# A change to a kernel

A Trainium2 kernel in raw Bass. Each change is traced through the code before it is run; then its result is given, and at the end why.

## The inputs

From the reference program:

~~~python
kernel_name = 'mk_adj_ffn_d2_adj_256_032f1b'
~~~

The reference program's inputs, by name, type and shape:

~~~text
x: float32 [128, 64, 256]
adj: int32 [128, 64, 64]
L0_gnn_W: float32 [256, 256]
L0_gnn_a: float32 [512, 1]
L0_ffn_router_w: float32 [8, 256]
L0_ffn_w1: float32 [8, 256, 256]
L0_ffn_b1: float32 [8, 256]
L0_ffn_w2: float32 [8, 256, 256]
L0_ffn_b2: float32 [8, 256]
L1_gnn_W: float32 [256, 256]
L1_gnn_a: float32 [512, 1]
L1_ffn_Wg: float32 [256, 8]
L1_ffn_bg: float32 [8]
L1_ffn_bias: float32 [8]
L1_ffn_W1: float32 [8, 256, 512]
L1_ffn_b1: float32 [8, 512]
L1_ffn_W2: float32 [8, 512, 256]
L1_ffn_b2: float32 [8, 256]
~~~

## The kernel

This version passes the check below. Parts that the changes do not touch are left out, as marked.

~~~python
import concourse.bass as bass
from concourse import mybir
from contextlib import ExitStack
F32 = mybir.dt.float32
F16 = mybir.dt.float16
BF16 = mybir.dt.bfloat16
I16 = mybir.dt.int16
I32 = mybir.dt.int32
U32 = mybir.dt.uint32
U8 = mybir.dt.uint8
ALU = mybir.AluOpType
ACT = mybir.ActivationFunctionType
AX = mybir.AxisListType
P = 128
GRAPHS = 128
NODES = 64
D = 256
KC = D // P
TOKENS = GRAPHS * NODES
TILES = TOKENS // P
WA = D + 2
GT = 8
GROUPS = TILES // GT
E = 8
TOPK = 2
SLOT = 256
ST = SLOT // P
SU = 4
MIXED = E // 2
PHASES = (1, TOPK)
BIG = [TOKENS * TOPK // SLOT // n for n in PHASES]
RUN = [n + MIXED for n in BIG]
KEYS = [n + ST * MIXED for n in BIG]
SLOTS = [n * m for n, m in zip(PHASES, RUN)]
STILES = [n * ST for n in SLOTS]
TURN = (SU, 2 * SU)
TURNS = [(n - 2) // m for n, m in zip(BIG, TURN)]
SV = SU * ST
AHEAD_G = 12
ROW = 2 * D + TOPK
RING = 2 * SU
EARLY = 7
HID = (256, 512)
NEG_BIG = -9000000000000000.0
EPS = 1e-5
# ... lines 46 to 49 left out
BATCH = 16
# ... lines 51 to 53 left out
ROOT_GUESS = 0x5F3759DF
def at(n):
    return n + AHEAD
def build(nc, x_in, adj, W_gnn, a_gnn, router, gate_b, gate_bias, w1, b1, w2, b2, out):
    ctx = ExitStack()
    with ctx:
        def sb(name, shape, dt=F32):
            return ctx.enter_context(nc.sbuf_tensor(name, shape, dt))
        def sem(name):
            return ctx.enter_context(nc.semaphore(name))
# ... lines 64 to 71 stand in the diff
        out_rows = out.rearrange("b n d -> (b n) d")
        X = sb("X", [P, TILES * D])
        WREG = sb("WREG", [P, E * 8 * HID[1]], F16)
        ident = sb("ident", [P, P])
        ident16 = sb("ident16", [P, P], F16)
# ... lines 77 to 101 left out
        stats = sb("stats", [P, TILES * 6])
# ... lines 103 to 105 left out
        col = {n: cols[:, k * TILES:(k + 1) * TILES] for k, n in enumerate(names)}
        pos_both = sb("pos_both", [P, PAIRS], I32)
        pos_i = [pos_both[:, k * TILES:(k + 1) * TILES] for k in range(TOPK)]
        gates = cols[:, names.index("w1") * TILES:(names.index("w1") + TOPK) * TILES]
        gather_row = sb("gather_row", [P, max(STILES)], U32)
        scatter_row = sb("scatter_row", [P, max(STILES)], U32)
# ... lines 112 to 118 left out
        arena = sb("arena", [P, 9888])
        used = [0]
        def carve(n, start=None):
            if start is not None:
                used[0] = start
            a = arena[:, used[0]:used[0] + n]
            used[0] += n
            assert used[0] <= 9888
            return a
# ... lines 128 to 133 left out
        a_rows = carve(2 * 2 * D)
        junk = carve(D)
        stage_w = sb("stage_w", [P, 2048])
        adj_sb = [b2_bc[:, 512 * k:512 * (k + 1)].bitcast(I32) for k in range(2)]
# ... lines 138 to 144 stand in the diff
        lg, lg2, pf, onesd = (carve(512, 0 if k == 0 else None) for k in range(4))
        big_a, big_b = ([carve(512) for f in range(TOPK)] for k in range(2))
        eqm, sc, M1, M2 = (carve(256, 9 * 512 if k == 0 else None).bitcast(F16) for k in range(4))
        cmp_t = carve(max(n * m for n, m in zip(PHASES, KEYS)) * E)
        cmp_small = carve(TOPK * E * E)
        msum = carve(256).bitcast(F16)
        past = carve(TOPK * (max(KEYS) + E))
        tmp_i = [carve(PAIRS).bitcast(I32) for k in range(2)]
        assert used[0] <= tables_at
        lanes, blocks = carve(P, tables_at).bitcast(BF16), carve(max(STILES)).bitcast(BF16)
# ... lines 155 to 166 stand in the diff
        bank = [ctx.enter_context(nc.psum_tensor(f"bank{k}", [P, 512], F32)) for k in range(8)]
        go = sem("go")
        pool_tick = sem("pool_tick")
        const_pool = sem("const_pool")
        const_ready = sem("const_ready")
        gnn_in = sem2("gnn_in")
        small_in = sem("small_in")
        b2_in = sem("b2_in")
        setup_dve = sem("setup_dve")
        setup_mm = sem("setup_mm")
        x_loaded = [sem(f"x_loaded_{k}") for k in range(4)]
        adj_loaded = [sem(f"adj_loaded_{k}") for k in range(2)]
        x_stored, gates_stored = sem("x_stored"), sem("gates_stored")
        weights_loaded = [sem2(f"weights_loaded_{k}") for k in range(2)]
# ... lines 181 to 203 stand in the diff
                    if s is not None:
                        eng.sem_inc(s, AHEAD)
        def loop_wait(eng, s, value):
            eng.wait_ge(s, value)
            eng.wait_ge(go, 1)
        def yT_copied(eng, L, i, q):
            if q % 4 == 3:
                loop_wait(eng, yT_act[L], at(i * 2 + q // 4 + 1))
# ... lines 212 to 216 left out
            def mark(self, ins):
                ins.then_inc(self.s, 1)
                self.n += 1
                return self.n
            def wait(self, n=None):
                loop_wait(self.eng, self.s, self.base + (self.n if n is None else n))
# ... lines 223 to 230 left out
        def cut(a, start, n):
            return a[:, start:start + n] if isinstance(start, int) else a[:, bass.ds(start, n)]
# ... lines 233 to 239 left out
        def xs(t, n=1):
            return cut(X, t * D, n * D)
        def one(name, t, n=1):
            return cut(cols, names.index(name) * TILES + t, n)
# ... lines 244 to 265 left out
        def phase(s, L, more=0):
            return [(n // RUN[L], n % RUN[L]) for n in range(s, min(s + more, SLOTS[L]))]
        def all_slots(eng, L, table, per, ahead, slot, apart=()):
# ... lines 269 to 282 left out
        def rows_of():
            return token_rows.rearrange("(t p) c -> p t c", p=P)
# ... lines 285 to 298 left out
        def _(sp):
# ... lines 300 to 339 left out
            for L in range(2):
                F = HID[L]
# ... lines 342 to 367 left out
                sp.wait_ge(E_mm[L], at(GROUPS))
                sp.dma_start(b2_bc[:], b2[L].rearrange("(one e) d -> one (e d)", one=1).to_broadcast([P, E * D])).then_inc(b2_in, 16)
                with sp.Fori(0, TILES // 16) as i:
                    for h in range(4):
# ... lines 372 to 383 stand in the diff
                        fetch_weights(E // 2 + j // 2, j % 2)
# ... lines 385 to 391 stand in the diff
                j = s % RING
                sp.wait_ge(row_done[1], at(s + 1))
                for a in range(ST):
                    sp.dma_start(first_rows[(ST * s + a) * P:(ST * s + a + 1) * P, :],
                                 token_row(ST * j + a, 0, ROW)).then_inc(kept(s)[0], 16)
            for s in range(SLOTS[1] - RING, SLOTS[1]):
                sp.wait_ge(*written(s))
        @block.gpsimd
        def _(pool):
# ... lines 401 to 436 left out
            def inverse_root(g):
                v, r, u = (one(n, g * GT, GT) for n in ("var", "rstd", "ta"))
                pool.wait_ge(var_ready[0], at(g + 1))
                for k in range(3):
# ... lines 441 to 443 left out
                    ins = nc.gpsimd.tensor_tensor(r, r, u, ALU.mult)
# ... lines 445 to 448 left out
            for L in range(2):
                F = HID[L]
                def cut_weights(e, k):
# ... lines 452 to 457 left out
                    loop_wait(pool, scaled[L], at(e * 4 + 2 * k + 2))
                    nc.gpsimd.tensor_tensor(lo, stage, hi, ALU.subtract).then_inc(split_done[L], 1)
# ... lines 460 to 462 left out
                def diagonal(g):
                    pool.wait_ge(Wh_ev[L], at(GT * g + GT))
# ... lines 465 to 480 stand in the diff
                                       allow_small_or_imprecise_dtypes=True).then_inc(tables_ready[L], 1)
                def low_part(e, k):
                    stage, hi, lo = weight_parts(L, e, k)
                    pool.wait_ge(high_ready[L], at(e * 2 + k + 1))
                    nc.gpsimd.tensor_tensor(lo, stage, hi, ALU.subtract).then_inc(split_done[L], 1)
                if L == 0:
# ... lines 487 to 500 left out
                    cut_weights(GROUPS - 1, 0)
                    cut_weights(GROUPS - 1, 1)
                    pool.wait_ge(setup_dve, 2)
                    one_hot_rows()
# ... lines 505 to 512 stand in the diff
                            low_part((g - 3) // 2, (g - 3) % 2)
                    for g in range(GROUPS - 3, GROUPS):
# ... lines 515 to 517 left out
                with pool.Fori(0, TILES // 16) as i:
                    for q in range(8):
                        loop_wait(pool, hi_ready[L], at(i * 8 + q + 1))
                        nc.gpsimd.tensor_tensor(y16_4[:, 2 * q:2 * q + 2, D:2 * D], y32_4[:, 2 * (q % 4):2 * (q % 4) + 2, :],
                                                y16_4[:, 2 * q:2 * q + 2, 0:D], ALU.subtract).then_inc(yl_ready[L], 1)
# ... lines 523 to 534 stand in the diff
                    if s >= RING:
                        pool.wait_ge(*(kept if s - RING < RUN[1] else written)(s - RING))
                    for a in range(ST):
                        nc.gpsimd.indirect_dma_start(
                            out=token_row(ST * j + a, 0, ROW), out_offset=None, in_=first_rows if f else token_rows,
                            in_offset=bass.IndirectOffsetOnAxis(ap=gather_row[:, ST * s + a:ST * s + a + 1], axis=0)
                        ).then_inc(rows_in[j], 16)
                def fetch_early(s):
                    j = s - RUN[1]
                    for a in range(ST):
                        nc.gpsimd.indirect_dma_start(
                            out=token_row(ST * (RING + j) + a, 0, ROW), out_offset=None, in_=token_rows,
                            in_offset=bass.IndirectOffsetOnAxis(ap=early_row[:, ST * j + a:ST * j + a + 1], axis=0)
# ... lines 548 to 559 left out
                if L == 0:
                    for t in range(STILES[0]):
                        if t == 0:
                            for t_ in range(AHEAD_G):
                                gather(t_)
                        if t + AHEAD_G < STILES[0]:
# ... lines 566 to 572 stand in the diff
                    pool.wait_ge(slots_ready[1], at(2))
                    for s in range(R, R + EARLY):
                        fetch_early(s)
                    phase_written()
                    pool.wait_ge(slots_ready[1], at(3))
# ... lines 578 to 586 left out
        def _(pe):
# ... lines 588 to 596 left out
            def turn_x(L, n, q):
                if L == 0:
# ... lines 599 to 605 stand in the diff
                        last = nc.tensor.transpose(bank[q % 2][:, (2 * a + c) * P:(2 * a + c + 1) * P],
                                                   xs(n * GT + 2 * q + a)[:, c * P:(c + 1) * P], ident[:])
                last.then_inc(xT_mm[L], 1)
            def project(L, n, q):
                pe.wait_ge(xT_ev[L], at(4 * n + q + 1))
# ... lines 611 to 641 left out
            for L in range(2):
                F = HID[L]
# ... lines 644 to 742 left out
                for g in range(PAIRS // BATCH):
                    pe.wait_ge(hot_ready[L], at(g + 1))
                    f = g * BATCH // TILES if L else 0
                    nt = STILES[L] // PHASES[L]
# ... lines 747 to 753 left out
                def turn_over(s, u, i):
# ... lines 755 to 761 stand in the diff
                    else:
                        loop_wait(pe, rows_in[u % RING], i * (16 * ST) + 16 * ST * (u // RING + 1))
                        source = [token_row(ST * (u % RING) + a, 0, D).bitcast(F16) for a in range(ST)]
# ... lines 765 to 769 left out
                def hidden(s, u, e):
                    loop_wait(pe, T_ev[L], at(s + 1))
                    width = SLOT // len(e)
                    for fc in range(FC):
                        for a, ea in enumerate(e):
# ... lines 775 to 777 left out
                            for kc in range(KC):
                                for wh, yh in ((0, 0), (0, 1), (1, 0)):
                                    tb = ((u % 2) * 4 + yh * KC + kc) * SLOT + a * width
# ... lines 781 to 803 left out
                first = of_slots(pe, slot_block, L, phase(0, L, 2), 8 * F)
# ... lines 805 to 811 left out
        def _(act):
            credit(act, by_act)
            A = nc.scalar.activation
# ... lines 815 to 818 left out
            def scale_rows(L, n, j):
# ... lines 820 to 823 left out
                if L == 1 and t == 4:
                    act.wait_ge(rstd_ready[1], at(2))
                act.wait_ge(Wh_mm[L], at(t + 1))
                A(Wh[n % 2][:, j * WA:(j + 1) * WA], Wh_bank(t), ACT.Identity,
                  scale=one("rstd", t), bias=minus_one[:]).then_inc(Wh_ev[L], 1)
            def diagonal(L, n):
                act.wait_ge(Wh_ev[L], at(GT * n + GT))
                act.wait_ge(E_mm[L], at(n))
# ... lines 832 to 843 stand in the diff
            def copy_probs(L, g):
                act.wait_ge(PT_mm[L], at(g + 1))
                act.wait_ge(H_mm[L], at(4 * g))
                for r in range(2):
                    pr = slice(r * NODES, (r + 1) * NODES)
                    ins = A(probsT.rearrange("p (t c) -> p t c", t=GT)[pr, :, r * NODES:(r + 1) * NODES],
                            bank[5][pr, :].rearrange("p (t j) -> p t j", t=GT), ACT.Copy)
                ins.then_inc(PT_ev[L], 1)
            def exp_of_rows(L, g, q):
                act.wait_ge(H_mm[L], at(4 * g + q + 1))
                act.wait_ge(x_done[L], at(4 * g + q - 1))
                A(elu_e[q % 2], bank[6 + q % 2][:], ACT.Exp, bias=plus_one[:]).then_inc(elu_exp[L], 1)
            def high_part(L, e, k):
                stage, hi, _ = weight_parts(L, e, k)
                act.wait_ge(weights_loaded[k][L], e * 16 + 16)
                A(hi, stage, ACT.Copy, scale=WSCALE)
                A(stage, stage, ACT.Copy, scale=WSCALE).then_inc(high_ready[L], 1)
# ... lines 861 to 882 stand in the diff
                        copy_xT(L, n, 0)
# ... lines 884 to 902 left out
                    if n < GROUPS:
                        scale_rows(L, n, 6)
                        scale_rows(L, n, 7)
# ... lines 906 to 918 stand in the diff
                def normalise(i, q):
                    p = i * 4 + q
                    loop_wait(act, yl_ready[L], at(p - 3))
                    for a in range(2):
                        t = 2 * p + a
                        b = (2 * q + a) * D
                        ins = A(y32[:, b:b + D], xs(t), ACT.Identity, scale=one("rs2", t), bias=one("nm2", t))
                    ins.then_inc(y_ready[L], 1)
# ... lines 927 to 956 left out
                if L == 0:
                    with act.Fori(0, TILES // 8) as i:
                        for v in range(8):
                            t = i * 8 + v
                            ins = A(xs(t), xs(t), ACT.Identity, scale=one("rstd", t), bias=one("nm2", t))
                        ins.then_inc(x_plus_y[L], 1)
                def activate(s, u, e):
                    loop_wait(act, h_mm[L], at(s + 1))
                    loop_wait(act, h_split[L], at(s - 1))
                    base = L * E * HID[0] // P
                    width = SLOT // len(e)
                    for fc in range(FC):
                        for a, ea in enumerate(e):
                            h0, b0 = ((u % 2) * 4 + fc) * SLOT + a * width, (fc % 2) * SLOT + a * width
# ... lines 971 to 984 stand in the diff
                all_slots(act, L, slot_expert, 1, 2, slot)
        @block.vector
        def _(dve):
            credit(dve, by_dve)
            V = nc.vector
            ch = Chain(dve, own)
            tt, stt, ts = V.tensor_tensor, V.scalar_tensor_tensor, V.tensor_scalar
            stats3 = stats[:].rearrange("p (t s) -> p t s", s=6)
            def st(k):
                return stats3[:, :, k:k + 1].rearrange("p t one -> p (t one)")
            def router_setup():
                dve.wait_ge(const_ready, 3)
                dve.wait_ge(setup_mm, 3)
                ch.mark(V.tensor_copy(rt_sb[:, 0:KC * E], bank[4][:, 0:KC * E]))
                ch.wait()
                ch.mark(ts(rt_sb[:], rt_sb[:], WSCALE, None, ALU.mult))
                ch.wait()
                rt3 = rt_sb[:].rearrange("p (c e) -> p c e", e=E)
                rt16_3 = rt16[:].rearrange("p (c e) -> p c e", e=2 * E)
                ch.mark(V.tensor_copy(rt16_3[:, :, 0:E], rt3))
                ch.wait()
                tt(rt16_3[:, :, E:2 * E], rt3, rt16_3[:, :, 0:E], ALU.subtract).then_inc(setup_dve, 1)
            def centre_weights(L):
                dve.wait_ge(setup_mm, L + 1)
                for c in range(KC):
                    ch.mark(stt(wg(L, c, 0, D), bank[4][:, 0:D], -1.0 / D, wg(L, c, 0, D), ALU.mult, ALU.add))
                ch.wait()
                for c in range(KC):
                    for j in range(2):
                        ch.mark(stt(junk, wg(L, c, 0, D), 1.0, a_rows[:, (2 * L + j) * D:(2 * L + j + 1) * D], ALU.mult, ALU.mult,
                                    accum_out=wg(L, c, D + j, 1)))
                        ch.wait()
                dve.sem_inc(setup_dve, 1)
            ch.mark(V.memset(probsT, 0.0))
            centre_weights(0)
            def mean_var(L):
# ... lines 1021 to 1027 left out
                stt(col["var"], col["tc"], 1.0 / D, col["td"], ALU.mult, ALU.add).then_inc(var_ready[L], 1)
            def rstd_of(L, n, r, m):
                dve.wait_ge(sd_ready[L], at(n))
                ch.mark(V.reciprocal(col[r], col["sd"]))
                ch.wait()
                ch.mark(stt(col[m], col["mean"], -1.0, col[r], ALU.mult, ALU.mult))
# ... lines 1034 to 1080 stand in the diff
                    ch.wait()
                    ch.mark(stt(u, u, -0.5, v, ALU.mult, ALU.mult))
                    ch.wait()
                    ins = stt(r_, u, 1.5, r_, ALU.add, ALU.mult)
                    if k < 2:
                        ch.mark(ins)
                ins.then_inc(rstd_ready[1], 1)
# ... lines 1088 to 1109 left out
            def add_relu(L, g, q):
                t = g * GT + 2 * q
                dve.wait_ge(elu_exp[L], at(4 * g + q + 1))
                stt(xs(t, 2), bank[6 + q % 2][:], -1.0, xs(t, 2), ALU.max, ALU.add).then_inc(relu_added[L], 1)
            def add_exp(L, g, q):
                t = g * GT + 2 * q
                dve.wait_ge(elu_exp[L], at(4 * g + q + 1))
                dve.wait_ge(relu_added[L], at(4 * g + q + 1))
                stt(xs(t, 2), elu_e[q % 2], 1.0, xs(t, 2), ALU.min, ALU.add).then_inc(x_done[L], 1)
            def second_stats(L, g):
                dve.wait_ge(x_done[L], at(4 * g + 4))
                for t in range(g * GT, (g + 1) * GT):
                    bn(t)
            for L in range(2):
                F = HID[L]
                FC = F // P
                if L == 1:
# ... lines 1127 to 1140 stand in the diff
                    if L == 1 and g + 1 < GROUPS:
                        first_rstd((g + 1) * GT, GT)
# ... lines 1143 to 1184 stand in the diff
                mean_var(L)
                rstd_of(L, 1, "rs2", "nm2")
                if L == 0:
                    ch.mark(ts(col["rstd"], col["rs2"], 1.0, None, ALU.add))
                    ch.wait()
                V.memset(ex[:], 0.0).then_inc(rs2_ready[L], 1)
# ... lines 1191 to 1332 left out
                def gate_values(w1, w2):
                    dve.wait_ge(e2_ready[L], at(1))
                    ch.mark(ts(col["tc"], col["ta"], 1.0, None, ALU.add))
                    ch.wait()
                    ch.mark(V.reciprocal(w1, col["tc"]))
                    ch.wait()
                    return tt(w2, col["ta"], w1, ALU.mult)
                by_gate = gates[:].rearrange("p (t k) -> p k t", k=TOPK)
                dve.wait_ge(tables_ready[L], at(2))
                for g in range(PAIRS // BATCH):
                    f = g * BATCH // TILES if L else 0
                    nt = STILES[L] // PHASES[L]
# ... lines 1345 to 1347 left out
                    now = slice(g * BATCH, (g + 1) * BATCH)
# ... lines 1349 to 1357 left out
                    if L == 0:
                        ch.wait(here)
                        tt(lanes_g, lanes_g, per_pair(row_code[:, now].bitcast(BF16), P), ALU.mult).then_inc(hot_ready[L], 1)
                    elif f == 0:
                        ch.wait()
                        tt(blocks_g, blocks_g, codes_g, ALU.mult).then_inc(hot_ready[L], 1)
                    else:
                        ch.wait()
                        places_g = hot(block_hot[g % 2], wide)[:, :, nt:2 * nt, :]
                        first_place = place_code[:, g * BATCH - TILES:(g + 1) * BATCH - TILES]
# ... lines 1368 to 1374 stand in the diff
                small_to = adj_e
                ct = [cmp_t[0:1, f * keys * E:(f + 1) * keys * E].rearrange("p (s e) -> p s e", e=E) for f in range(ph)]
                cs = [cmp_small[0:1, f * E * E:(f + 1) * E * E].rearrange("p (s e) -> p s e", e=E) for f in range(ph)]
                to_slot, to_small = past[0:1, 0:ph * keys], past[0:1, TOPK * max(KEYS):TOPK * max(KEYS) + ph * E]
# ... lines 1379 to 1391 left out
                for f in range(ph):
                    ch.mark(V.tensor_reduce(to_small[:, f * E:(f + 1) * E], cs[f], AX.X, ALU.add))
                ch.wait()
                for f in range(ph):
                    ch.mark(tt(late[f], late[f], to_small[:, f * E:(f + 1) * E], ALU.add))
# ... lines 1397 to 1410 stand in the diff
                    ts(scatter_row[:, nt:2 * nt].bitcast(I32), codes[:, nt:2 * nt], 16, FIRST_CODE + TOKENS, ALU.arith_shift_right,
                       ALU.bitwise_xor).then_inc(slots_ready[L], 1)
                def copy_T(s, u):
                    loop_wait(dve, T_mm[L], at(s + 1))
                    loop_wait(dve, h_mm[L], at(s - 1))
                    V.tensor_copy(tT[:, (u % 2) * 4 * SLOT:(u % 2 + 1) * 4 * SLOT], bank[u % 2][:].bitcast(F16)).then_inc(T_ev[L], 1)
# ... lines 1417 to 1423 left out
                def copy_out(s, u, i, e):
# ... lines 1425 to 1428 left out
                    for a, ea in enumerate(e):
                        o0 = u % SU * ST * D + a * width
                        ins = stt(o_sb[:, o0:o0 + width].rearrange("p (a d) -> p a d", d=D),
# ... lines 1432 to 1484 left out
~~~

## The check

Each version is built for the chip and then run in the instruction-level simulator with its race detector on. The run must end, and the outputs must be finite and agree with the reference within bounds. A version can fail by a data race, a semaphore race, a deadlock, NaN or inf, wrong values, a read of memory that it has not written, or a refusal by the build. The simulator fills memory that was never written with NaN and refuses most reads of bytes that still belong to an earlier tile.

## Change 1, to the kernel above

~~~diff
--- before.py
+++ after.py
@@ -64,8 +64,8 @@
         def sem2(name):
             return [ctx.enter_context(nc.semaphore(f"{name}_{L}")) if single_layer.get(name, L) == L else None for L in range(2)]
         single_layer = {"pool_diag": 0, "pool_rstd": 0, "mask_ready": 0, "scaled": 0, "act_diag": 1, "rstd_ready": 1, "high_ready": 1, "x_plus_y": 0,
-                        "combined": 0, "gates_ready": 1, "row_done": 1, "low_mm": 1, "low_done": 1, "squares_done": 1, "mean_ready": 1}
-        table = nc.dram_tensor("split_tokens", (TOKENS, 2 * D), F16, kind="Internal").ap()
+                        "weighted": 0, "row_done": 1, "low_mm": 1, "low_done": 1}
+        table = nc.dram_tensor("split_tokens", (TOKENS, D + TOPK), F32, kind="Internal").ap()
         yslots = nc.dram_tensor("expert_outputs", (STILES[0] * P, D), F32, kind="Internal").ap()
         token_rows = nc.dram_tensor("token_rows", (TOKENS, ROW), F32, kind="Internal").ap()
         first_rows = nc.dram_tensor("first_rows", (RUN[1] * SLOT, ROW), F32, kind="Internal").ap()
@@ -138,7 +138,7 @@
         diag = b2_bc[:, 1024:1536]
         s1_up = b2_bc[:, 1536:1536 + GT]
         squared = [b2_bc[:, k * D:(k + 1) * D] for k in range(4)]
-        ring0 = WREG[:, 4 * 8 * HID[1]:].bitcast(F32)
+        chosen_by = [stats[:, k * STILES[0]:(k + 1) * STILES[0]] for k in range(TOPK)]
         y32 = carve(8 * D, 0)
         y16 = carve(16 * D).bitcast(F16)
         yT = carve(2 * 2 * D).bitcast(F16)
@@ -155,12 +155,16 @@
         lane_hot = [carve(P * BATCH // 2, 0 if h == 0 else None).bitcast(BF16) for h in range(2)]
         block_hot = [carve(max(STILES) * BATCH // 2).bitcast(BF16) for h in range(2)]
         assert used[0] <= 9 * 512
-        gat = carve(SV * D, 0).bitcast(F16)
+        gat = carve(SV * (D + TOPK), 0)
         tT = carve(2 * 2 * SLOT).bitcast(F16)
         hid = carve(2 * 4 * SLOT)
         hid_hi = carve(4 * SLOT).bitcast(F16)
         hid_lo = carve(4 * SLOT).bitcast(F16)
         o_sb = carve(SV * D)
+        picked = carve(SV)
+        part = carve(SV)
+        def gathered_row(u, start, n):
+            return gat[:, u * (D + TOPK) + start:u * (D + TOPK) + start + n]
         def token_row(k, start, n):
             return X[:, k * ROW + start:k * ROW + start + n]
         assert (RING + EARLY) * ST * ROW <= TILES * D
@@ -181,23 +185,25 @@
         y_stored = [sem2(f"y_stored_{k}") for k in range(4)]
         gathered = [sem(f"gathered_{k}") for k in range(SU)]
         stored = [sem(f"stored_{k}") for k in range(SU)]
-        y_gathered = [sem(f"y_gathered_{k}") for k in range(4)]
+        first_added = [sem(f"first_added_{k}") for k in range(2)]
+        both_added = [sem(f"both_added_{k}") for k in range(2)]
         rows_in = [sem(f"rows_in_{k}") for k in range(RING)]
-        early_in, early_from = y_gathered[0:(EARLY + 3) // 4], 16 * TOPK * TILES // 4
+        early_in, early_from = first_added, 16 * TILES // 2
         scattered = [sem(f"scattered_{k}") for k in range(RING)]
         row_stored = [(stored[k], 16 + 16 * (SLOTS[0] // SU)) for k in range(SU)] + [(x_loaded[k], 16 * (TILES // 16)) for k in range(RING - SU)]
         own = sem("dve_own")
+        weighed = sem("weighed")
         tables_ready, mask_ready, pool_diag, pool_rstd, scaled, split_done, yl_ready = by_pool = [sem2(n) for n in (
             "tables_ready", "mask_ready", "pool_diag", "pool_rstd", "scaled", "split_done", "yl_ready")]
         xT_mm, Wh_mm, E_mm, PT_mm, H_mm, yT_mm, logit_mm, rank_mm, inv_mm, T_mm, h_mm, o_mm, low_mm = by_pe = [sem2(n) for n in (
             "xT_mm", "Wh_mm", "E_mm", "PT_mm", "H_mm", "yT_mm", "logit_mm", "rank_mm", "inv_mm", "T_mm", "h_mm", "o_mm", "low_mm")]
-        (act_diag, exp_done, PT_ev, Wh_ev, elu_exp, xT_ev, y_ready, sd_ready, high_ready, e2_ready, h_act, x_plus_y, yT_act, low_done, squares_done) = by_act = [sem2(n) for n in (
+        (act_diag, exp_done, PT_ev, Wh_ev, elu_exp, xT_ev, y_ready, sd_ready, high_ready, e2_ready, h_act, x_plus_y, yT_act, low_done, weighted) = by_act = [sem2(n) for n in (
             "act_diag", "exp_done", "PT_ev", "Wh_ev", "elu_exp", "xT_ev", "y_ready", "sd_ready",
-            "high_ready", "e2_ready", "h_act", "x_plus_y", "yT_act", "low_done", "squares_done")]
-        (combined, var_ready, rstd_ready, sm_ready, norm_ready, relu_added, x_done, rs2_ready, hi_ready, yT_ev, gap_ready,
-         msum_ready, gates_ready, hot_ready, slots_ready, T_ev, h_high, h_split, o_ev, row_done, mean_ready) = by_dve = [sem2(n) for n in (
-            "combined", "var_ready", "rstd_ready", "sm_ready", "norm_ready", "relu_added", "x_done", "rs2_ready", "hi_ready",
-            "yT_ev", "gap_ready", "msum_ready", "gates_ready", "hot_ready", "slots_ready", "T_ev", "h_high", "h_split", "o_ev", "row_done", "mean_ready")]
+            "high_ready", "e2_ready", "h_act", "x_plus_y", "yT_act", "low_done", "weighted")]
+        (var_ready, rstd_ready, sm_ready, norm_ready, relu_added, x_done, rs2_ready, hi_ready, yT_ev, gap_ready,
+         msum_ready, gates_ready, hot_ready, slots_ready, T_ev, h_high, h_split, o_ev, row_done) = by_dve = [sem2(n) for n in (
+            "var_ready", "rstd_ready", "sm_ready", "norm_ready", "relu_added", "x_done", "rs2_ready", "hi_ready",
+            "yT_ev", "gap_ready", "msum_ready", "gates_ready", "hot_ready", "slots_ready", "T_ev", "h_high", "h_split", "o_ev", "row_done")]
         def credit(eng, sems):
             for pair in sems:
                 for s in pair:
@@ -372,12 +378,9 @@
                         sp.wait_ge(yl_ready[L], at(i * 8 + 2 * h + 2))
                         y4 = y16[:, 4 * h * 512:(4 * h + 4) * 512]
                         now = bass.ds(i * 16 + 4 * h, 4)
-                        if L == 0:
-                            sp.dma_start(table.rearrange("(t p) c -> p t c", p=P)[:, now, :],
-                                         y4.rearrange("p (t c) -> p t c", t=4)).then_inc(y_stored[h][L], 16)
-                        else:
-                            sp.dma_start(rows_of()[:, now, 0:D],
-                                         y4.bitcast(F32).rearrange("p (t c) -> p t c", t=4)).then_inc(y_stored[h][L], 16)
+                        rows_here = rows_of() if L else table.rearrange("(t p) c -> p t c", p=P)
+                        sp.dma_start(rows_here[:, now, 0:D],
+                                     y4.bitcast(F32).rearrange("p (t c) -> p t c", t=4)).then_inc(y_stored[h][L], 16)
                 if L == 1:
                     for j in range(2, E):
                         sp.wait_ge(low_mm[1], at(2 * (j - 2) + 2))
@@ -385,7 +388,7 @@
                 if L == 0:
                     for s in range(SLOTS[0]):
                         u = s % SU
-                        sp.wait_ge(o_ev[L], at(s + 1))
+                        sp.wait_ge(weighted[0], at(s + 1))
                         sp.dma_start(yslots[s * SLOT:(s + 1) * SLOT, :].rearrange("(a p) d -> p a d", p=P),
                                      o_sb[:, u * ST * D:(u + 1) * ST * D].rearrange("p (a d) -> p a d", a=ST)).then_inc(stored[u], 16)
             for s in range(RUN[1]):
@@ -465,16 +468,19 @@
                     pool.wait_ge(E_mm[L], at(g))
                     nc.gpsimd.tensor_tensor(diag.rearrange("p (t j) -> p t j", t=GT), rows(stacked_id[:], GT),
                                             bc(s_of(g, 1), NODES), ALU.mult).then_inc(pool_diag[L], 1)
-                def gather_outputs(g):
-                    for t in range(g * GT, (g + 1) * GT):
-                        if t >= 2 * GT and t % 2 == 0:
-                            pool.wait_ge(xT_mm[1], at((t - 2 * GT) // 2 + 1))
-                        for k in range(TOPK):
-                            o = (TOPK * (t % (2 * GT)) + k) * D
-                            nc.gpsimd.indirect_dma_start(
-                                out=ring0[:, o:o + D], out_offset=None, in_=yslots,
-                                in_offset=bass.IndirectOffsetOnAxis(ap=pos_i[k][:, t:t + 1].bitcast(U32), axis=0)
-                            ).then_inc(y_gathered[t // 4 % 4], 16)
+                def add_choice(k, h):
+                    landed = (first_added, both_added)[k][h % 2]
+                    if h >= 2:
+                        pool.wait_ge(landed, 64 * (h // 2))
+                    if k:
+                        pool.wait_ge(first_added[h % 2], 64 * (h // 2 + 1))
+                    elif h >= 4:
+                        pool.wait_ge(xT_mm[1], at(2 * (h - 3)))
+                    for t in range(4 * h, 4 * h + 4):
+                        nc.gpsimd.indirect_dma_start(
+                            out=xs(t), out_offset=None, in_=yslots,
+                            in_offset=bass.IndirectOffsetOnAxis(ap=pos_i[k][:, t:t + 1].bitcast(U32), axis=0),
+                            compute_op=ALU.add).then_inc(landed, 16)
                 def one_hot_rows():
                     for t_, n in ((lanes, P), (blocks, max(STILES))):
                         nc.gpsimd.iota(t_.rearrange("p (l t) -> p l t", t=2), pattern=[[1, n], [0, 2]], base=0, channel_multiplier=0,
@@ -505,8 +511,13 @@
                 else:
                     for u in range(SU):
                         pool.wait_ge(stored[u], 16 + 16 * (SLOTS[0] // SU))
+                    pool.wait_ge(x_plus_y[0], at(TILES // 8))
+                    add_choice(0, 0)
                     for g in range(GROUPS):
-                        gather_outputs(g)
+                        for h in range(2 * g, 2 * g + 2):
+                            if h + 1 < 2 * GROUPS:
+                                add_choice(0, h + 1)
+                            add_choice(1, h)
                         if g == 1:
                             one_hot_rows()
                         if g >= 3:
@@ -523,12 +534,13 @@
                 for h in range(4):
                     pool.wait_ge(y_stored[h][L], 16 + 16 * (TILES // 16))
                 pool.wait_ge(slots_ready[L], at(1))
+                pool.wait_ge(gates_stored, 16 + 16 * L)
                 def gather(t):
                     u = t % SV
                     if u % ST == 0 and t >= SV:
                         pool.wait_ge(T_mm[0], at(t // ST - SU + 1))
                     nc.gpsimd.indirect_dma_start(
-                        out=gat[:, u * 512:(u + 1) * 512], out_offset=None, in_=table,
+                        out=gathered_row(u, 0, D + TOPK), out_offset=None, in_=table,
                         in_offset=bass.IndirectOffsetOnAxis(ap=gather_row[:, t:t + 1], axis=0)).then_inc(gathered[u // ST], 16)
                 def fetch(s):
                     f, j = s // RUN[1], s % RING
@@ -566,7 +578,6 @@
                             gather(t + AHEAD_G)
                 else:
                     pool.wait_ge(x_stored, 16 * GROUPS)
-                    pool.wait_ge(gates_stored, 16)
                     R = RUN[1]
                     for s in range(R):
                         fetch(s)
@@ -599,7 +610,7 @@
                     c = 2 * n + q // 2
                     pe.wait_ge(x_loaded[c % 4], 16 * (c // 4) + 16)
                 else:
-                    pe.wait_ge(combined[0], at(GT * n + 2 * q + 2))
+                    pe.wait_ge(both_added[q // 2], 64 * (n + 1))
                 pe.wait_ge(xT_ev[L], at(4 * n + q - 1))
                 for a in range(2):
                     for c in range(KC):
@@ -755,7 +766,7 @@
                     v = u % TURN[L]
                     if L == 0:
                         loop_wait(pe, gathered[u % SU], i * (16 * ST) + 16 * ST * (u // SU + 1))
-                        source = [gat[:, (u % SU * ST + a) * 512:(u % SU * ST + a + 1) * 512] for a in range(ST)]
+                        source = [gathered_row(u % SU * ST + a, 0, D).bitcast(F16) for a in range(ST)]
                     elif isinstance(s, int) and RUN[1] <= s < RUN[1] + EARLY:
                         pe.wait_ge(early_in[(s - RUN[1]) // 4], early_from + 16 * ST * min(4, EARLY - (s - RUN[1]) // 4 * 4))
                         source = [token_row(ST * (RING + s - RUN[1]) + a, 0, D).bitcast(F16) for a in range(ST)]
@@ -832,12 +843,6 @@
                 for j in range(GT):
                     A(diag[:, j * NODES:(j + 1) * NODES], stacked_id[:], ACT.Identity, scale=s_of(n, 1)[:, j:j + 1])
                 A(s1_up, s_of(n, 0), ACT.Identity, bias=plus_two[:]).then_inc(act_diag[L], 1)
-            def squares(g, h):
-                act.wait_ge(mean_ready[1], at(2 * g + h + 1))
-                act.wait_ge(squares_done[1], at(2 * g + h))
-                for t in range(g * GT + 4 * h, g * GT + 4 * h + 4):
-                    ins = A(squared[t % 4], xs(t), ACT.Square, bias=one("tb", t), accum_out=one("var", t))
-                ins.then_inc(squares_done[1], 1)
             def exponent(L, g):
                 act.wait_ge(sm_ready[L], at(g + 1))
                 A(scores, scores, ACT.Exp).then_inc(exp_done[L], 1)
@@ -861,22 +866,17 @@
             for L in range(2):
                 F = HID[L]
                 FC = F // P
-                if L == 1:
-                    squares(0, 0)
                 copy_xT(L, 0, 0)
                 copy_xT(L, 0, 1)
                 if L == 1:
                     for j in range(4):
                         scale_rows(L, 0, j)
-                    squares(0, 1)
                 copy_xT(L, 0, 2)
                 copy_xT(L, 0, 3)
                 for j in range(4 * L, GT):
                     scale_rows(L, 0, j)
                 if L == 1:
                     diagonal(L, 0)
-                    squares(1, 0)
-                    squares(1, 1)
                 for g in range(GROUPS):
                     n = g + 1
                     if n < GROUPS:
@@ -906,13 +906,8 @@
                     exp_of_rows(L, g, 1)
                     if n < GROUPS and L == 1:
                         diagonal(L, n)
-                    ahead = L == 1 and g + 2 < GROUPS
                     exp_of_rows(L, g, 2)
-                    if ahead:
-                        squares(g + 2, 0)
                     exp_of_rows(L, g, 3)
-                    if ahead:
-                        squares(g + 2, 1)
                 act.wait_ge(var_ready[L], at(1 if L else GROUPS + 1))
                 A(col["sd"], col["var"], ACT.Sqrt, bias=eps_col[:]).then_inc(sd_ready[L], 1)
                 act.wait_ge(rs2_ready[L], at(1))
@@ -971,14 +966,32 @@
                             ins = A(hid[:, h0:h0 + width], bank[2 + 2 * (u % 2) + fc // 2][:, b0:b0 + width],
                                     ACT.Gelu if L == 0 else ACT.Relu, bias=cut(b1T, ea * FC + (base + fc), 1), scale=1.0 / WSCALE)
                     ins.then_inc(h_act[L], 1)
+                def weigh(s, u):
+                    def picks(k, a):
+                        return cut(chosen_by[k], ST * s + a, 1)
+                    loop_wait(act, o_ev[0], at(s + 1))
+                    for a in range(ST):
+                        r = u % SU * ST + a
+                        A(part[:, r:r + 1], gathered_row(r, D, 1), ACT.Identity, scale=picks(0, a)).then_inc(weighed, 1)
+                    for a in range(ST):
+                        r = u % SU * ST + a
+                        loop_wait(act, weighed, s * (2 * ST) + a + 1)
+                        A(picked[:, r:r + 1], gathered_row(r, D + 1, 1), ACT.Identity, scale=picks(1, a), bias=part[:, r:r + 1]).then_inc(weighed, 1)
+                    for a in range(ST):
+                        r = u % SU * ST + a
+                        loop_wait(act, weighed, s * (2 * ST) + ST + a + 1)
+                        ins = A(o_sb[:, r * D:(r + 1) * D], o_sb[:, r * D:(r + 1) * D], ACT.Identity, scale=picked[:, r:r + 1])
+                    ins.then_inc(weighted[0], 1)
                 def slot(s, u, i, es):
+                    if L == 0:
+                        weigh(s, u)
                     if u + 2 < SLOTS[L]:
                         activate(s + 2, u + 2, es[2])
-                if L == 1:
-                    act.wait_ge(gates_ready[1], at(1))
-                    with nc.allow_non_contiguous_dma(reason="two gates at the end of each token's row"):
-                        act.dma_start(rows_of()[:, :, 2 * D:ROW], gates[:].rearrange("p (t k) -> p t k", k=TOPK)).then_inc(gates_stored, 16)
-                act.wait_ge(slots_ready[L], at(1))
+                act.wait_ge(gates_ready[L], at(1))
+                rows_here, last_column = (rows_of(), 2 * D) if L else (table.rearrange("(t p) c -> p t c", p=P), D)
+                with nc.allow_non_contiguous_dma(reason="two gates at the end of each token's row"):
+                    act.dma_start(rows_here[:, :, last_column:last_column + TOPK], gates[:].rearrange("p (t k) -> p t k", k=TOPK)).then_inc(gates_stored, 16)
+                act.wait_ge(slots_ready[L], at(1 if L else 2))
                 first = of_slots(act, slot_expert, L, phase(0, L, 2), 1)
                 for s in range(2):
                     activate(s, s, first[s])
@@ -1034,47 +1047,34 @@
                 ch.wait()
             def bn(t):
                 ch.mark(V.bn_stats(stats[:, t * 6:(t + 1) * 6], xs(t)))
-            def add_outputs(g, h):
-                t0 = g * GT + 4 * h
-                dve.wait_ge(x_plus_y[0], at(TILES // 8))
-                dve.wait_ge(y_gathered[t0 // 4 % 4], 128 * (g // 2 + 1))
-                for k in range(TOPK):
-                    for t in range(t0, t0 + 4):
-                        o = (TOPK * (t % (2 * GT)) + k) * D
-                        ins = stt(xs(t), ring0[:, o:o + D], one(f"w{k + 1}", t), xs(t), ALU.mult, ALU.add,
-                                  **(dict(accum_out=one("mean", t)) if k else {}))
-                        if k:
-                            ins.then_inc(combined[0], 1)
-                    if k == 0:
-                        ch.mark(ins)
-                        ch.wait()
-                dve.wait_ge(combined[0], at(t0 + 4))
-                ts(one("tb", t0, 4), one("mean", t0, 4), -1.0 / D, None, ALU.mult).then_inc(mean_ready[1], 1)
             def first_stats(L, g, h):
+                if L == 1:
+                    dve.wait_ge(both_added[h], 64 * (g + 1))
                 for t in range(g * GT + 4 * h, g * GT + 4 * h + 4):
                     c = t // 4
-                    dve.wait_ge(x_loaded[c % 4], 16 * (c // 4) + 16)
+                    if L == 0:
+                        dve.wait_ge(x_loaded[c % 4], 16 * (c // 4) + 16)
                     bn(t)
-            def first_norm(L, g):
-                ch.wait()
-                b, c, d = (one(n, g * GT, GT) for n in ("tb", "tc", "td"))
-                ch.mark(tt(b, cut(st(1), g * GT, GT), cut(st(4), g * GT, GT), ALU.subtract))
-                ch.mark(tt(c, cut(st(2), g * GT, GT), cut(st(5), g * GT, GT), ALU.add))
+            def first_norm(L, first, n):
+                ch.wait()
+                b, c, d = (one(name, first, n) for name in ("tb", "tc", "td"))
+                ch.mark(tt(b, cut(st(1), first, n), cut(st(4), first, n), ALU.subtract))
+                ch.mark(tt(c, cut(st(2), first, n), cut(st(5), first, n), ALU.add))
                 ch.wait()
                 ch.mark(stt(d, b, 0.25, b, ALU.mult, ALU.mult))
                 ch.wait()
-                v, r = (one(n, g * GT, GT) for n in ("var", "rstd"))
+                v, r = (one(name, first, n) for name in ("var", "rstd"))
                 ch.mark(ts(c, c, 1.0 / D, EPS, ALU.mult, ALU.add))
                 ch.wait()
                 ch.mark(tt(v, c, d, ALU.add))
                 ch.wait()
-                ts(r.bitcast(I32), v.bitcast(I32), -0.5, float(ROOT_GUESS), ALU.mult, ALU.add).then_inc(var_ready[0], 1)
+                guess = ts(r.bitcast(I32), v.bitcast(I32), -0.5, float(ROOT_GUESS), ALU.mult, ALU.add)
+                if L == 0:
+                    guess.then_inc(var_ready[0], 1)
+                else:
+                    ch.mark(guess)
             def first_rstd(first, n):
                 v, r_, u = (one(c, first, n) for c in ("var", "rstd", "ta"))
-                dve.wait_ge(squares_done[1], at((first + n) // 4))
-                ch.mark(ts(v, v, 1.0 / D, EPS, ALU.mult, ALU.add))
-                ch.wait()
-                ch.mark(ts(r_.bitcast(I32), v.bitcast(I32), -0.5, float(ROOT_GUESS), ALU.mult, ALU.add))
                 for k in range(3):
                     ch.wait()
                     ch.mark(tt(u, r_, r_, ALU.mult))
@@ -1127,14 +1127,12 @@
                     ch.mark(V.memset(probsT, 0.0))
                 for g in range(2):
                     for h in range(2):
-                        if L == 1:
-                            add_outputs(g, h)
-                            if g == 0:
-                                first_rstd(4 * h, 4)
-                        else:
-                            first_stats(L, g, h)
-                    if L == 0:
-                        first_norm(L, g)
+                        first_stats(L, g, h)
+                        if L == 1 and g == 0:
+                            first_norm(L, 4 * h, 4)
+                            first_rstd(4 * h, 4)
+                    if L == 0 or g:
+                        first_norm(L, g * GT, GT)
                 for g in range(GROUPS):
                     ahead = g + 2 < GROUPS
                     soft(L, g)
@@ -1143,42 +1141,27 @@
                     if g:
                         add_relu(L, g - 1, 3)
                     if g:
-                        add_exp(L, g - 1, 2 + (L == 0))
+                        add_exp(L, g - 1, 3)
                     normalise_probs(L, g)
-                    if g and L == 1:
-                        add_exp(L, g - 1, 3)
                     if g:
                         second_stats(L, g - 1)
-                    if L == 0:
-                        if ahead:
-                            first_stats(L, g + 2, 0)
-                        add_relu(L, g, 0)
-                        add_exp(L, g, 0)
-                        if ahead:
-                            first_stats(L, g + 2, 1)
-                        add_relu(L, g, 1)
-                        add_exp(L, g, 1)
-                        if ahead:
-                            first_norm(L, g + 2)
-                        if g == 3:
-                            centre_weights(1)
-                        if g == 5:
-                            router_setup()
-                        add_relu(L, g, 2)
-                        add_exp(L, g, 2)
-                    else:
-                        if ahead:
-                            add_outputs(g + 2, 0)
-                        add_relu(L, g, 0)
-                        if ahead:
-                            add_outputs(g + 2, 1)
-                        add_relu(L, g, 1)
-                        add_exp(L, g, 0)
-                        add_relu(L, g, 2)
-                        add_exp(L, g, 1)
+                    if ahead:
+                        first_stats(L, g + 2, 0)
+                    add_relu(L, g, 0)
+                    add_exp(L, g, 0)
+                    if ahead:
+                        first_stats(L, g + 2, 1)
+                    add_relu(L, g, 1)
+                    add_exp(L, g, 1)
+                    if ahead:
+                        first_norm(L, (g + 2) * GT, GT)
+                    if L == 0 and g == 3:
+                        centre_weights(1)
+                    if L == 0 and g == 5:
+                        router_setup()
+                    add_relu(L, g, 2)
+                    add_exp(L, g, 2)
                 add_relu(L, GROUPS - 1, 3)
-                if L == 1:
-                    add_exp(L, GROUPS - 1, 2)
                 add_exp(L, GROUPS - 1, 3)
                 second_stats(L, GROUPS - 1)
                 ch.wait()
@@ -1368,7 +1351,7 @@
                         ch.mark(tt(places_g, blocks_g, per_pair(first_place.bitcast(BF16), nt), ALU.mult))
                         ch.wait()
                         tt(blocks_g, blocks_g, codes_g, ALU.mult).then_inc(hot_ready[L], 1)
-                    if L == 1 and g == 1:
+                    if g == 1:
                         gate_values(by_gate[:, 0, :], by_gate[:, 1, :]).then_inc(gates_ready[L], 1)
                 row0 = lambda a, n: a[0:1, :].rearrange("p (one e) -> p one e", one=1).to_broadcast([1, n, E])
                 key = lambda n: slot_key[L][0:1, 0:n].rearrange("p (s one) -> p s one", one=1).to_broadcast([1, n, E])
@@ -1397,14 +1380,19 @@
                 ch.wait()
                 ch.mark(ts(slot_expert[:, 0:ph * keys], to_slot, float(E - 1), None, ALU.min))
                 ch.mark(ts(slot_block[:, 0:ph * keys], to_slot, float(E - 1), float(8 * F), ALU.min, ALU.mult))
-                if L == 0:
-                    ch.mark(gate_values(col["w1"], col["w2"]))
                 ch.wait()
                 dve.wait_ge(inv_mm[L], at(PAIRS // BATCH))
                 nt = ST * RUN[L]
                 codes = bank[2][:, 0:nt * (2 * ph - 1)].bitcast(I32)
                 ts(gather_row[:, 0:nt].bitcast(I32), codes[:, 0:nt], 16, TOKENS - 1, ALU.arith_shift_right, ALU.bitwise_and).then_inc(slots_ready[L], 1)
-                if L == 1:
+                if L == 0:
+                    second = scatter_row[:, 0:nt].bitcast(I32)
+                    ch.mark(ts(second, codes, 30, 1, ALU.arith_shift_right, ALU.bitwise_and))
+                    ch.wait()
+                    ch.mark(V.tensor_copy(chosen_by[1], second))
+                    ch.wait()
+                    ts(chosen_by[0], chosen_by[1], -1.0, 1.0, ALU.mult, ALU.add).then_inc(slots_ready[0], 1)
+                else:
                     ts(early_row.bitcast(I32), codes[:, nt:nt + ST * EARLY], 16, TOKENS - 1, ALU.arith_shift_right,
                        ALU.bitwise_and).then_inc(slots_ready[L], 1)
                     ts(gather_row[:, nt:2 * nt].bitcast(I32), codes[:, 2 * nt:3 * nt], 16, PLACE_CODE - 1, ALU.arith_shift_right, ALU.bitwise_and)
~~~

### Trace

1. The hunks, in order.
- Semaphore names: `combined`, `squares_done`, `mean_ready` go. `weighted` comes (layer 0), and `gates_ready` now has both layers. `table` becomes (8192, 258) F32.
- `ring0` goes. `chosen_by` is two views of `stats`, STILES[0] columns each.
- `gat` becomes SV*(D+TOPK) columns. `picked` and `part` are carved.
- `y_gathered` becomes `first_added` and `both_added`. `early_in` is aliased onto `first_added`. `weighed` is added.
- SP stores 256 of 258 columns into `table`, and the store of `yslots` waits for `weighted`.
- Pool: `add_choice` replaces `gather_outputs`, accumulating by DMA into X. `gather` fetches 258 columns. The `gates_stored` wait moves up.
- PE: `turn_x` waits on `both_added`, and `source` comes from `gathered_row`.
- ACT: `squares` goes and `weigh` comes. The gates go to DRAM in both layers.
- DVE: `add_outputs` goes, `first_stats` and `first_norm` serve layer 1, and the choice flags are decoded from `codes`.

2. Constants. BIG = [64, 32], RUN = [68, 36], SLOTS = [68, 72], STILES = [136, 144], SV = 8, RING = 8, 16 halves. `chosen_by` takes 272 of `stats`' 384 columns. The slot-phase arena is 2064 + 1024 + 2048 + 1024 + 1024 + 2048 + 8 + 8 = 9248 of 9888 columns, so `carve` does not assert. Semaphores: out go `combined`, `squares_done`, `mean_ready` and four `y_gathered`; in come `weighted`, a second `gates_ready`, four added-sems and `weighed`. Seven for seven.

3. `table` contents. SP writes columns 0:D and ACT writes D:D+2, disjoint bytes. Pool waits for `y_stored`, `slots_ready` at(1) and `gates_stored` 16 + 16*L before any gather. With one DMA per layer the values are 16 and 32. The gates are computed at g == 1, signalled by `gates_ready[L]` and awaited by ACT. The gathered gate columns are therefore written before they are fetched.

4. Does the flag decode read the right bits? `ts(second, codes, 30, 1, ...)` takes bit 14 of the upper half. The token mask is 8191, and layer 1 xors with FIRST_CODE + TOKENS. FIRST_CODE is in a left-out line, so the flag bit is not proven; a value of 8192 would make bit 14 mark the second choice. The read of bank 2 now extends past the first `slots_ready` increment. PE writes bank 2 in `hidden` only after `T_ev`, which `copy_T` raises later on DVE, and `ch.wait()` stands between. `scatter_row[:, 0:136]` fits in 144 columns. ACT waits for at(2), after both flag views exist.

5. `add_choice`. Start: (0,0); then (0,1),(1,0); (0,2),(1,1). Each call adds 4*16 = 64. (1,0) waits `first_added[0]` >= 64, and only half 0 has incremented it. (0,2) first waits `first_added[0]` >= 64. Last: (1,15) waits `first_added[1]` >= 512 and `both_added[1]` >= 448. The two accumulates into one tile are separated by a full completion count, which the Trainium skill's DMA page asks for accumulating DMAs. X is otherwise complete, by the `x_plus_y` wait. The readers wait 64*(g+1) or 64*(n+1) on `both_added`. `early_from` = 512 is exactly the final count of each `first_added`.

6. Can `add_choice` deadlock? (0,4) waits `xT_mm[1]` at(2), which needs only (1,0). (0,6) waits at(6), the first half of group 1, and (1,5) follows it; DVE needs (1,5) in iteration 0 after `add_relu(L, 0, 0)`. PE's order for the first half of `turn_x(1,1)` is left out, but its printed waits need only group 0 copied and (1,2) landed, which Pool issues before (0,6). No cycle is shown.

7. `stats` reuse. Layer 1's `bn` overwrites `chosen_by` only after `both_added`, which follows all `stored` waits, which follow `weighted`. Ordered.

8. `weigh` chain on ACT. Slot s uses `weighed` values 4s+1, 4s+2 for `part` and 4s+3, 4s+4 for `picked`, matching four increments per slot. Each dependent ACT read waits for its producer. SP's store waits `weighted[0]` at(s+1), so the scaled `o_sb` is what leaves. Whether DVE reaches `copy_out(s)` before needing `h_act(s+2)` lies in left-out lines.

9. Lifetime of the gathered rows. Before, `gat` was read by PE only, and the reuse guard is still:
`if u % ST == 0 and t >= SV: pool.wait_ge(T_mm[0], at(t // ST - SU + 1))`.
Now there is a second reader: `A(part[...], gathered_row(r, D, 1), ...)` and `A(picked[...], gathered_row(r, D + 1, 1), ...)`, each issued after `loop_wait(act, o_ev[0], at(s + 1))`. Is that read finished before the row is gathered over?

10. First trip: gathers t = 0..7 fill rows 0..7. t = 8 has u = 0 and waits `T_mm[0]` at(1), the transposes of slot 0. It then writes `gathered_row(0, 0, 258)`, columns 0..257, gates included. ACT's `weigh(0, 0)` reads columns 256 and 257 of rows 0 and 1 only after `o_ev` of slot 0. That needs `T_ev`, the hidden matmuls, the activation, the split, the output matmuls and `copy_out`, all later than T_mm = 1. The write of t = 8 and ACT's read of columns 256 and 257 therefore have no edge between them.

11. Middle trip: t = 80 (slot 40, u = 0) waits T_mm at(37), the transpose of slot 36, while `weigh(36)` waits `o_ev` at(37). Last: t = 134, slot 67, waits T_mm at(64) against `weigh(63)`. The same gap everywhere.

12. Might another wait close it? The Pool loop prints whole: `for t_ in range(AHEAD_G): gather(t_)` and then `gather(t + AHEAD_G)`. The first burst, 0..11, already includes t = 8..11, with only `T_mm` waits. The waits before `gather` (`y_stored`, `slots_ready`, `gates_stored`) come before the slots. At the counts awaited, `gathered` and `T_mm` carry no news of ACT's `weigh` of the slot that is gathered over. PE's transpose of slot 0 does not depend on ACT's weighing of slot 0. Nothing closes it.

13. Consequence. The DMA can land the gates of slot 4's tokens before ACT reads slot 0's, so rows would also be weighted wrongly. The detector meets the unordered write and read of `gat` first, as the edge is missing on every schedule. The flag encoding and the DVE slot order stay unproven, but neither shows a fault. The forecast is a data race on columns D and D+1 of `gat`, between Pool's indirect gather for slot s+4 and ACT's `weigh(s)`.

Verdict before the run: it fails with a data race (chance of passing: 6 in 100).

### Result

The version failed with a data race.

~~~text
RaceCondition: Single-core race (core 0)
READ(arena) without proper synchronization with prior op WRITE(arena) that updates gathered_0 to 48, but this READ only waited on gathered_0 >= 32. The prior op is SDMA packets on SWDGE queue 0 (qPoolDynamic) engines 0,1,2,3,4,5,6,7,8,9,10,11,12,13,14,15 (#8 on engine 0).
Prior Instruction I-1081 :  PL DMACopy out=[dt.float32@arena_set:[[9888, 128], [1, 258]]] in=[dt.float32@split_tokens_set:[[258, 8192], [1, 258]], dt.uint32@gather_row_set+8:[[144, 128], [1, 1]], R[Pool_last_index_1079]] queue=qPoolDynamic mode=Copy oob_is_err=True cce_op=AluOpType.bypass single_packet=False ant_dge_precooked=False  update:S[gathered_0]+=16
Current Instruction I-19655 : ACT Activation out=[dt.float32@arena_set+9240:[[9888, 128], [1, 1]]] in=[dt.float32@arena_set+256:[[9888, 128], [1, 1]], 0, dt.float32@stats_set:R[Activation_tmp_19653][[384, 128], [1, 1]], 0] func=ActivationFunctionType.Identity  update:S[weighed]++1
~~~

## Trying a fix

Steps 9 to 12 found this fault. The WRITE is the gather of t = 8, taking gathered_0 to 48. The ACT READ of arena+256, row 0's first gate, writes part at 9240 and knows only gathered_0 >= 32. A repair must supply `weighted`; layer 1's `probsT` memset likely lacks that edge too.

~~~diff
--- before.py
+++ after.py
@@ -540,4 +540,5 @@
                     if u % ST == 0 and t >= SV:
                         pool.wait_ge(T_mm[0], at(t // ST - SU + 1))
+                        pool.wait_ge(weighted[0], at(t // ST - SU + 1))
                     nc.gpsimd.indirect_dma_start(
                         out=gathered_row(u, 0, D + TOPK), out_offset=None, in_=table,
@@ -1125,4 +1126,5 @@
                 FC = F // P
                 if L == 1:
+                    dve.wait_ge(weighted[0], at(SLOTS[0]))
                     ch.mark(V.memset(probsT, 0.0))
                 for g in range(2):
~~~

For t = 8 the new wait is at(1), raised after `weigh(0, 0)` has read both rows' gates; for t = 134 it is at(64), slot 63. Slots 0 to 3 are gathered without it, so slot 0 can finish and no cycle appears. The DVE wait at at(68) needs only ACT work whose inputs DVE has already produced. No space or semaphore is added. The flag bit in `codes` and the order of `add_choice` against left-out PE lines remain the main risks. Chance of passing: 77 in 100.

The patched version passed the check.

The run confirms that an edge from behind ACT's last gate read closes the race, in the simulator (the patched version was not run on a chip). The gate reads themselves come after slot s's `o_ev`, so while `weigh` reads them there the gather of slot s + 4 has to follow that in any case. Beyond the need, it also waits for the scaling of slot s's `o_sb`. "A repair must supply `weighted`" is therefore too strict: by the printed lines, a wait for `weighed` at 4 * (s + 1) would also order the gather after the gate reads (not run). The `probsT` wait guessed at a left-out address, untested alone.

## Why change 1 failed

The rule, from the message, is that a read needs an order with a write of the same bytes. In the earlier passing kernel PE was the only printed reader of `gat`, and `T_mm` guarded it.

A chip would likely be harmed (not run). The Trainium skill's overview calls unsynced access by independent engines a real hazard. Slot 4's gates could scale slot 0's outputs.

The trace in hindsight. The forecast was right. Steps 9 and 10 decided it: the guard covers PE's read but not the new one. Step 2's sum of 9248 agrees with where `part` stands. Recounted numbers hold: at(37) for t = 80, at(64) for t = 134, and 512 and 448 for the last `add_choice`. Step 4 (the value of `FIRST_CODE`), step 6 (PE's order) and step 8 (DVE's slot order) rested on left-out lines. The failing run settles none of them; the patched version keeps those lines and passed, so they hold in the simulator.

To carry over. When a ring buffer's rows gain columns read by another engine, check that the refill is ordered after that engine's last read too, since the old reader's semaphore need not say anything of the new one.
